# A change to a kernel

A Trainium2 kernel in raw Bass for eight cores. Each change is traced through the code before it is run; then its result is given, and at the end why.

## The inputs

From the reference program:

~~~python
kernel_name = 'mk_prb_d1_jaxref_1024_3732dc'
def setup_inputs(seed: int = 0):
    np.random.seed(seed)
    _w = jnp.asarray
    def _L0_attn_setup():
        import jax, jax.numpy as jnp
        import numpy as np
        B, T, D, H = (4, 2048, 1024, 16)
        HD = D // H
        def l2_norm(x, eps=1e-12):
            return x / jnp.maximum(jnp.linalg.norm(x, axis=-1, keepdims=True), eps)
        key = jax.random.key(seed)
        ks = jax.random.split(key, 11)
        std = 0.02
        w = lambda k, shape: jax.random.normal(k, shape, jnp.float32) * std
        return dict(x=jax.random.normal(ks[0], (B, T, D), jnp.float32), Wq=w(ks[1], (D, D)), Wk=w(ks[2], (D, D)), Wv=w(ks[3], (D, D)), Wgamma=w(ks[4], (D, H)), Wf1=w(ks[5], (D, HD)), Wf2=w(ks[6], (HD, D)), Wog1=w(ks[7], (D, HD)), Wog2=w(ks[8], (HD, D)), norm_w=jnp.ones((D,), jnp.float32), Wo=w(ks[9], (D, D)))
    _L0_attn_in = _L0_attn_setup()
    def _L0_ffn_setup():
        import jax, jax.numpy as jnp
        import numpy as np
        D_IN, D_HID = (1024, 4096)
        def _ternary(key, shape):
            return jax.random.randint(key, shape, -1, 2).astype(jnp.float32)
        def _tlin(x, w, s):
            return jnp.einsum('bsi,oi->bso', x, w) * s
        key = jax.random.key(seed)
        ks = jax.random.split(key, 12)
        inv = lambda fan: 1.0 / np.sqrt(fan).astype(np.float32)
        return {'x': jax.random.normal(ks[0], (4, 2048, D_IN), dtype=jnp.float32), 'w1_w': _ternary(ks[1], (D_HID, D_IN)), 'w1_s': jax.random.uniform(ks[2], (D_HID,), dtype=jnp.float32) * inv(D_IN), 'w2_w': _ternary(ks[3], (D_HID, D_IN)), 'w2_s': jax.random.uniform(ks[4], (D_HID,), dtype=jnp.float32) * inv(D_IN), 'h1_w': _ternary(ks[5], (D_HID, D_HID)), 'h1_s': jax.random.uniform(ks[6], (D_HID,), dtype=jnp.float32) * inv(D_HID), 'h2_w': _ternary(ks[7], (D_HID, D_HID)), 'h2_s': jax.random.uniform(ks[8], (D_HID,), dtype=jnp.float32) * inv(D_HID), 'w3_w': _ternary(ks[9], (D_IN, D_HID)), 'w3_s': jax.random.uniform(ks[10], (D_IN,), dtype=jnp.float32) * inv(D_HID)}
    _L0_ffn_in = _L0_ffn_setup()
    _d = {
        "L0_attn_x": _L0_attn_in["x"],
        "L0_attn_Wq": _L0_attn_in["Wq"],
        "L0_attn_Wk": _L0_attn_in["Wk"],
        "L0_attn_Wv": _L0_attn_in["Wv"],
        "L0_attn_Wgamma": _L0_attn_in["Wgamma"],
        "L0_attn_Wf1": _L0_attn_in["Wf1"],
        "L0_attn_Wf2": _L0_attn_in["Wf2"],
        "L0_attn_Wog1": _L0_attn_in["Wog1"],
        "L0_attn_Wog2": _L0_attn_in["Wog2"],
        "L0_attn_norm_w": _L0_attn_in["norm_w"],
        "L0_attn_Wo": _L0_attn_in["Wo"],
        "L0_ffn_w1_w": _L0_ffn_in["w1_w"],
        "L0_ffn_w1_s": _L0_ffn_in["w1_s"],
        "L0_ffn_w2_w": _L0_ffn_in["w2_w"],
        "L0_ffn_w2_s": _L0_ffn_in["w2_s"],
        "L0_ffn_h1_w": _L0_ffn_in["h1_w"],
        "L0_ffn_h1_s": _L0_ffn_in["h1_s"],
        "L0_ffn_h2_w": _L0_ffn_in["h2_w"],
        "L0_ffn_h2_s": _L0_ffn_in["h2_s"],
        "L0_ffn_w3_w": _L0_ffn_in["w3_w"],
        "L0_ffn_w3_s": _L0_ffn_in["w3_s"],
    }
    _x0 = _d["L0_attn_x"]
    _d["L0_attn_x"] = jax.random.normal(jax.random.fold_in(jax.random.key(seed), 1), (8, 4096, 1024), dtype=_x0.dtype)
    del _x0
    return _d
~~~

## The kernel

This version passes the check below. Parts that the changes do not touch are left out, as marked.

~~~python
import numpy as np
import ml_dtypes
import concourse.bass as bass
import concourse.mybir as mybir
from concourse.bass_utils import run_bass_kernel_spmd
from contextlib import ExitStack
BF16 = mybir.dt.bfloat16
F32 = mybir.dt.float32
AF = mybir.ActivationFunctionType
ALU = mybir.AluOpType
AX = mybir.AxisListType
BND = ml_dtypes.bfloat16
T, D, NH, HD, CH = 4096, 1024, 16, 64, 64
BT = 1024
NB = T // BT
NT = T // 128
SBK = 16
def _tile_ocp(w):
    din, dout = w.shape
    dc, oc = din // 128, dout // 128
    return np.ascontiguousarray(
        w.reshape(dc, 128, oc, 128).transpose(2, 1, 0, 3).reshape(oc, 128, dc * 128))
def host_prepare(inputs):
    g = lambda n: np.ascontiguousarray(np.asarray(inputs[n], dtype=np.float32))
    cm = {}
# ... lines 26 to 32 left out
    for nm, k in (("s1", "L0_ffn_w1_s"), ("s2", "L0_ffn_w2_s"),
                  ("sh1", "L0_ffn_h1_s"), ("sh2", "L0_ffn_h2_s"),
                  ("s3", "L0_ffn_w3_s")):
        cm[nm] = np.ascontiguousarray(g(k).reshape(-1, 128).T)
    by_half = np.arange(1024).reshape(8, 2, 64).transpose(1, 0, 2).reshape(-1)
    for nm, k in (("wq", "L0_attn_Wq"), ("wk", "L0_attn_Wk")):
        cm[nm] = np.ascontiguousarray(g(k).reshape(8, 128, 1024))
# ... lines 40 to 44 left out
    f1og1 = np.concatenate([g("L0_attn_Wf1"), g("L0_attn_Wog1")], axis=1)
    cm["f1og1"] = np.ascontiguousarray(f1og1.reshape(8, 128, 128).transpose(1, 0, 2).reshape(128, 1024))
    cm["f2og2"] = np.ascontiguousarray(np.concatenate([g("L0_attn_Wf2"), g("L0_attn_Wog2")[:, by_half]], axis=0))
    cm["actc"] = np.tile(np.array([[1e-5, 1.0, 4e-5, 0.0]], np.float32), (128, 1))
    su = np.triu(np.ones((CH, CH), np.float32), 1)
    iu = np.triu(np.ones((CH, CH), np.float32), 0)
    cm["mask"] = np.ascontiguousarray(
        np.concatenate([np.concatenate([su, iu], 1)] * 2, 0)).astype(BND)
    lc = np.zeros((128, 128), np.float32)
    lc[0:64, 0:64] = iu
# ... lines 55 to 63 stand in the diff
def declare_io(nc):
    d = {}
    def di(name, shape, dtype, kind="ExternalInput"):
        d[name] = nc.dram_tensor(name, list(shape), dtype, kind=kind).ap()
    di("x", (T, D), F32)
    di("xT", (D, T), F32)
    for nm in ("wq", "wk", "wv"):
# ... lines 71 to 76 left out
    di("h2t", (32, 128, 4096), F32)
    di("w3t", (8, 128, 4096), F32)
    di("wot", (8, 128, 1024), F32)
    for nm, n in (("s1", 32), ("s2", 32), ("sh1", 32), ("sh2", 32), ("s3", 8), ("nw", 8)):
        di(nm, (128, n), F32)
    di("actc", (128, 4), F32)
# ... lines 83 to 89 stand in the diff
        di(nm, (32, 128, T), BF16, kind="Internal")
    di("pd", (64, 2, 64, 8, 64), BF16, kind="Internal")
    for nm in ("nd", "ed"):
        di(nm, (64, 16, 64, 64), BF16, kind="Internal")
    di("fmd", (NT, 128, 2048), BF16, kind="Internal")
    di("vd", (64, 2, 64, 512), BF16, kind="Internal")
# ... lines 96 to 101 left out
    for tk in range(NT):
# ... lines 103 to 109 left out
def build_program():
    nc = bass.Bass("TRN2", target_bir_lowering=False)
    io = declare_io(nc)
    stack = ExitStack()
    PRE, PLACE, TAIL = unit_places()
# ... lines 115 to 117 left out
    def sem(name):
        return stack.enter_context(nc.semaphore("s_" + name))
    def sem2(name):
        return [sem(name + "0"), sem(name + "1")]
    def sem3(name):
        return [sem(name + "0"), sem(name + "1"), sem(name + "2")]
    def sem4(name):
        return [sem(name + "%d" % i) for i in range(4)]
    def sb(name, shape, dtype, st):
        return st.enter_context(nc.sbuf_tensor(name, shape, dtype))
    with stack:
        lcum = sb("c_lcum", [128, 128], BF16, stack)
# ... lines 130 to 136 stand in the diff
        sh1c = sb("c_sh1", [128, 32], F32, stack)
        sh2c = sb("c_sh2", [128, 32], F32, stack)
        s3c = sb("c_s3", [128, 8], F32, stack)
        nwc = sb("c_nw", [128, 8], F32, stack)
        f2og2 = sb("c_f2og2", [128, 1024], BF16, stack)
# ... lines 142 to 148 stand in the diff
        b45 = stack.enter_context(nc.psum_tensor("b45", [128, 1024], F32))
        b67 = stack.enter_context(nc.psum_tensor("b67", [128, 1024], F32))
        with ExitStack() as st:
# ... lines 152 to 154 left out
            pack = [sb("pack%d" % i, [128, 3072], BF16, st) for i in range(2)]
            gkb = sb("gkb", [128, 1024], BF16, st)
            em = sb("em", [128, 1024], BF16, st)
# ... lines 158 to 175 stand in the diff
            rst = sb("rst", [128, 2], F32, st)
            tg = sb("tg", [128, 16], F32, st)
            gp = sb("gp", [128, 16], F32, st)
            ss = sb("ss", [128, 16], F32, st)
            rn = sb("rn", [128, 16], F32, st)
        HB = [sb("HB%d" % i, [128, 32 * BT], BF16, stack) for i in range(2)]
# ... lines 182 to 206 left out
        xy = [hst[0][:].bitcast(F32), hst[1][:].bitcast(F32), xy2[:], f2og2[:].bitcast(F32)]
        hds = (io["hd1"], io["hd2"], io["hd3"])
        E_STORES = 8 * SBK
        s_const, s_pw, s_wqkv = sem("const"), sem("pw"), sem3("wqkv")
# ... lines 211 to 217 stand in the diff
        s_gm, s_ga, s_gp, s_v, s_vc, s_vs = (
            sem("gm"), sem("ga"), sem("gp"), sem("v"), sem("vc"), sem2("vs"))
        s_gk, s_abs, s_ez, s_ln1, s_mn, s_gkb = (
            sem("gk"), sem("abs"), sem("ez"), sem("ln1"), sem("mn"), sem("gkb"))
# ... lines 222 to 232 stand in the diff
            sem("ma"), sem("m1"), sem("B"), sem("um"), sem("U"), sem("ku"), sem("pu"), sem("sa"), sem("S"),
            sem2("gmv"), sem("kt"))
        s_og, s_th, s_g, s_gb, s_gv, s_gl, s_gr, s_on, s_os = (
            sem("og"), sem("th"), sem("g"), sem("gb"), sem("gv"), sem("gl"), sem("gr"), sem("on"), sem("os"))
        s_wo, s_wn, s_ol = sem("wo"), sem("wn"), sem3("ol")
        s_fF, s_fW, s_fx, s_y1, s_y, s_ys = (
            sem("fF"), sem("fW"), sem4("fx"), sem("y1"), sem("y"), sem4("ys"))
# ... lines 240 to 242 left out
        def pe_unit(e, nu, both=True):
            b, u = nu // 64, nu % 64
            oc, ts = unit_ot(nu)
            slot, bk = nu // 4, nu % 2
# ... lines 247 to 256 left out
            for dc in range(8):
                mm = e.matmul(dn01[:, bk * 512:bk * 512 + 512], r[:, w + dc * 128:w + dc * 128 + 128],
# ... lines 259 to 263 left out
        def pe_unit_b(e, nu):
            b, u = nu // 64, nu % 64
            oc, ts = unit_ot(nu)
            bk = nu % 2
# ... lines 268 to 271 left out
            for dc in range(8):
                mm = e.matmul(b23[:, bk * 512:bk * 512 + 512], r[:, w + dc * 128:w + dc * 128 + 128],
                              xn[b % 2][:, dc, ts * 512:ts * 512 + 512], start=(dc == 0), stop=(dc == 7))
            mm.then_inc(s_l1b, 1)
        def pe_proj(e, tk, kind):
            b, c0 = tk // 8, (tk % 8) * 128
            for hf in range(2):
                for dc in range(8):
                    mm = e.matmul(b45[:, hf * 512:hf * 512 + 512], xn[b % 2][:, dc, c0:c0 + 128],
                                  wqkv[:, kind, dc, hf * 512:hf * 512 + 512], start=(dc == 0), stop=(dc == 7))
            return mm
        def pe_xnt(e, j):
            P = b45 if j >= 8 or j % 2 == 0 else b67
            e.wait_ge(s_xnm, j + 1)
            if 2 <= j < 8:
                e.wait_ge(s_xe, j - 1)
            for dc in range(8):
                mm = e.matmul(P[:, dc * 128:dc * 128 + 128], xnt_of(j)[:, dc * 128:dc * 128 + 128], ident[:],
                              start=True, stop=True)
            mm.then_inc(s_xT, 1)
        def pe_pack(e, tk, kind):
            if kind == 0:
                e.wait_ge(s_kb, tk + 1)
            if kind == 1:
                e.wait_ge(s_fk, tk + 1)
                e.wait_ge(s_ab, tk + 1)
            if kind == 2:
                e.wait_ge(s_fa, tk + 1)
                e.wait_ge(s_pk, tk + 1)
            for p in range(8):
                m = kind * 1024 + p * 128
# ... lines 303 to 312 stand in the diff
            F = fm[tk % 2]
            for pl in range(4):
                p = half * 4 + pl
                for hp in range(2):
                    r0 = hp * 64
                    o0 = hp * 512 + pl * 128
                    for c in range(2):
                        mm = e.matmul(b67[c * 64:c * 64 + 64, o0:o0 + 128], F[r0:r0 + 64, p, c * 64:c * 64 + 64],
                                      F[r0:r0 + 64, 8 + p:24:8, c * 64:c * 64 + 64],
                                      start=True, stop=True, tile_position=(r0, c * 64), skip_group_check=True)
            mm.then_inc(s_ap, 1)
        def tensor_p1(e):
            e.wait_ge(s_id, SBK)
            for j in range(4):
                pe_xnt(e, j)
            for nu in PRE[0:2]:
                pe_unit(e, nu)
            for j in range(4, 8):
# ... lines 331 to 337 stand in the diff
                    e.wait_ge(s_xe, 8 * (b + 1))
                if tk:
                    e.wait_ge(s_ep, tk)
# ... lines 341 to 346 left out
                if tk % 4 == 0:
                    if tk == 0:
                        e.wait_ge(s_pw, 3 * SBK)
                    for dc in range(8):
                        mm = e.matmul(b67[:, 0:512], f1og1[:, dc * 128:dc * 128 + 128],
                                      xn[b % 2][:, dc, c0:c0 + 512], start=(dc == 0), stop=(dc == 7))
                    mm.then_inc(s_z, 1)
                for dc in range(8):
# ... lines 355 to 368 stand in the diff
                    e.wait_ge(s_wqkv[1], 8 * SBK)
                pe_proj(e, tk, 1).then_inc(s_k, 1)
# ... lines 371 to 386 left out
                for hf in range(2):
                    mm = e.matmul(b45[:, hf * 512:hf * 512 + 512], zog[0:64, tk * 128:tk * 128 + 128],
# ... lines 389 to 406 left out
                e.wait_ge(s_gkb, tk + 1)
                if tk + 8 < NT:
                    e.wait_ge(s_xe, tk + 9)
                for hf in range(2):
                    mm = e.matmul(b45[:, hf * 512:hf * 512 + 512], lcum[:], gkb[:, hf * 512:hf * 512 + 512],
                                  start=True, stop=True)
                mm.then_inc(s_c1, 1)
                if tk:
                    e.wait_ge(s_ape, 2 * tk)
                else:
                    e.wait_ge(s_ga, 1)
                for hf in range(2):
                    mm = e.matmul(b67[:, hf * 512:hf * 512 + 512], lcum2[:], gkb[:, hf * 512:hf * 512 + 512],
                                  start=True, stop=True)
                mm.then_inc(s_c2, 1)
                for nu in PLACE[tk, 6]:
                    pe_unit(e, nu)
            for k, nu in enumerate(TAIL):
# ... lines 425 to 433 stand in the diff
                if k == 4:
                    pe_pack(e, NT - 1, 2)
                if k == 5:
                    e.wait_ge(s_fq, NT)
                    pe_ap(e, NT - 1, 0)
# ... lines 439 to 444 stand in the diff
            slot, n, bk = 64 + Gd // 2, k * 4 + blk, Gd % 2
            if half == 0:
                if ts == 0:
                    e.wait_ge(s_wl[slot % 3], SBK * (slot // 3 + 1))
                if G % 64 == 0:
                    e.wait_ge(s_hl[n % 2], 32 * SBK * (n // 2 + 1))
                if Gd < 2:
                    e.wait_ge(s_l1t, 256)
                else:
                    e.wait_ge(s_hg, Gd - 1)
            for dc in range(half * 16, half * 16 + 16):
                mm = e.matmul(dn01[:, bk * 512:bk * 512 + 512], ring[slot % 3][:, dc * 128:dc * 128 + 128],
                              HB[(n + 1) % 2][:, dc * BT + ts * 512:dc * BT + ts * 512 + 512],
                              start=(dc == 0), stop=(dc == 31))
            if half == 1:
                mm.then_inc(s_hm, 1)
# ... lines 461 to 464 left out
        def pe_chain(e, c, pos):
            tk, cp = c // 2, c % 2
            tb = tk % 2
            if pos == 0:
# ... lines 469 to 476 left out
                for p in range(8):
                    for hp in range(2):
# ... lines 479 to 483 left out
                        mm = e.matmul(b23[o0:o0 + 64, 512 + p * 64:512 + p * 64 + 64],
                                      fmr[tb][r0:r0 + 64, 8 + p, cp * 64:cp * 64 + 64], Sst[r0:r0 + 64, p * 64:p * 64 + 64],
                                      start=(p == 0), stop=False, tile_position=(r0, o0), skip_group_check=True)
                mm.then_inc(s_m1, 1)
            if pos == 2:
                e.wait_ge(s_B, c + 1)
                if c == 0:
                    e.wait_ge(s_em, NT)
                    e.wait_ge(s_ep, NT)
                else:
                    e.wait_ge(s_U, c)
                for p in range(8):
                    for hp in range(2):
                        r0 = hp * 64
                        mm = e.matmul(b45[r0:r0 + 64, p * 64:p * 64 + 64], er[tb][r0:r0 + 64, cp, p, :],
                                      Bsb[r0:r0 + 64, p * 64:p * 64 + 64],
                                      start=True, stop=True, tile_position=(r0, r0), skip_group_check=True)
                mm.then_inc(s_um, 1)
# ... lines 502 to 508 stand in the diff
                        o0 = 64 - r0
                        e.matmul(b67[r0:r0 + 64, p * 64:p * 64 + 64], kr[tb][r0:r0 + 64, cp, p * 64:p * 64 + 64],
                                 Usb[r0:r0 + 64, p * 64:p * 64 + 64],
                                 start=True, stop=True, tile_position=(r0, r0), skip_group_check=True)
                        mm = e.matmul(b23[o0:o0 + 64, 512 + p * 64:512 + p * 64 + 64], pr[tb][r0:r0 + 64, cp, p, :],
                                      Usb[r0:r0 + 64, p * 64:p * 64 + 64],
                                      start=False, stop=True, tile_position=(r0, o0), skip_group_check=True)
                mm.then_inc(s_pu, 1)
                if c:
                    e.wait_ge(s_th, c)
                for hp in range(2):
                    o0 = 64 - hp * 64
                    mm = e.matmul(b45[o0:o0 + 64, 512:1024], zog[64:128, c * 64:c * 64 + 64],
                                  f2og2[64:128, hp * 512:hp * 512 + 512],
                                  start=True, stop=True, tile_position=(64, o0), skip_group_check=True)
                mm.then_inc(s_og, 1)
        def pe_ot(e, tk, hf):
# ... lines 526 to 529 left out
            for i in range(4):
                m = hf * 512 + i * 128
                mm = e.matmul(b67[:, 512 + i * 128:640 + i * 128], gt[tk % 2][:, m:m + 128], ident[:],
# ... lines 533 to 546 left out
        def tensor_p4(e):
# ... lines 548 to 551 left out
            for m in range(32):
                blk, oc = m // 8, m % 8
# ... lines 554 to 556 left out
                if oc == 0:
                    e.wait_ge(s_hl[n % 2], 32 * SBK * (n // 2 + 1))
                for ts in range(2):
                    if m >= 2:
                        e.wait_ge(s_y, 2 * (m - 2) + ts + 1)
                    for dc in range(32):
                        mm = e.matmul(pf[:, ts * 512:ts * 512 + 512], ring[slot % 3][:, dc * 128:dc * 128 + 128],
                                      HB[(n + 1) % 2][:, dc * BT + ts * 512:dc * BT + ts * 512 + 512],
                                      start=(dc == 0), stop=(dc == 31))
                    mm.then_inc(s_fF, 1)
                if m == 0:
                    e.wait_ge(s_wn, 8)
                for ts in range(2):
# ... lines 570 to 572 left out
                    for dc in range(8):
                        mm = e.matmul(pw[:, ts * 512:ts * 512 + 512], wo[:, oc, dc * 128:dc * 128 + 128],
                                      oln[hh % 3][:, dc, :], start=(dc == 0), stop=(dc == 7))
                    mm.then_inc(s_fW, 1)
            for s in s_ys:
# ... lines 578 to 590 stand in the diff
                e.wait_ge(s_mv, j)
            e.bn_stats(st6[:, 0:6], x[:, 0:512]).then_inc(s_bn, 1)
            e.bn_stats(st6[:, 6:12], x[:, 512:1024]).then_inc(s_bn, 1)
            e.wait_ge(s_bn, 2 * (j + 1))
            if j >= 2:
                e.wait_ge(s_xnm, j - 1)
            e.bn_aggr(mv[:, (j % 2) * 2:(j % 2) * 2 + 2], st6[:]).then_inc(s_mv, 1)
        def dve_ln_norm(e, j):
# ... lines 599 to 602 left out
            e.tensor_scalar(xnt_of(j)[:], xb_of(j)[:], mv[:, (j % 2) * 2:(j % 2) * 2 + 1],
                            rst[:, j % 2:j % 2 + 1], op0=ALU.subtract, op1=ALU.mult).then_inc(s_xnm, 1)
        def dve_unit(e, nu):
            oc, ts = unit_ot(nu)
# ... lines 607 to 615 stand in the diff
            e.wait_ge(s_ap, n + 1)
            if half == 0 and tk:
                e.wait_ge(s_ns, 12 * SBK * tk)
            e.tensor_tensor(npt[:, half].rearrange("p a h t -> p h a t"),
                            b67[:].rearrange("p (h a t) -> p h a t", h=8, a=2),
                            mask[:].rearrange("p (a t) -> p a t", a=2).unsqueeze(1).broadcast_to((128, 8, 2, 64)),
                            op=ALU.mult).then_inc(s_ape, 1)
        def dve_fm(e, tk, kind):
            pb = tk % 2
            e.wait_ge(s_pT, 3 * tk + kind + 1)
            if kind == 2 and tk >= 2:
                e.wait_ge(s_fs[pb], SBK * (tk // 2))
            e.tensor_copy(fm[pb][:, kind * 8:kind * 8 + 8, :].rearrange("p a b -> p (a b)"),
                          b67[:]).then_inc(s_fk if kind == 0 else s_fq, 1)
        def vector_p1(e):
            for j in range(9):
                if j < 8:
# ... lines 633 to 644 stand in the diff
                if j < NT:
                    dve_ln_stats(e, j)
                for nu in PLACE[tk, 0]:
                    dve_unit(e, nu)
# ... lines 649 to 653 left out
                e.reduce_sum(ss[:], h16(ksq[:]), axis=AX.X).then_inc(s_ss, 1)
# ... lines 655 to 660 left out
                if tk:
                    e.wait_ge(s_eg, tk)
# ... lines 663 to 799 left out
        def vector_p4(e):
# ... lines 801 to 805 left out
            for n in range(64):
                m, ts = n // 2, n % 2
                oc = m % 8
# ... lines 809 to 816 left out
                e.tensor_tensor(b, b, pw[:, ts * 512:ts * 512 + 512], op=ALU.add).then_inc(s_y, 1)
        def act_rstd(e, j):
            r = rst[:, j % 2:j % 2 + 1]
            e.wait_ge(s_mv, j + 1)
            e.activation(r, mv[:, (j % 2) * 2 + 1:(j % 2) * 2 + 2], AF.Ln, bias=actc[:, 0:1]).then_inc(s_lnr, 1)
            e.wait_ge(s_lnr, j + 1)
            e.activation(r, r, AF.Exp, scale=-0.5).then_inc(s_rs, 1)
        def act_xe(e, j):
            P = b45 if j >= 8 or j % 2 == 0 else b67
# ... lines 826 to 835 stand in the diff
            if tk >= 2:
                e.wait_ge(s_fs[pb], SBK * (tk // 2))
            e.copy(fm[pb][:, 8:16, :].rearrange("p a b -> p (a b)"), b67[:]).then_inc(s_fa, 1)
        def act_unit(e, nu):
            oc, bk = unit_ot(nu)[0], nu % 2
            e.wait_ge(s_l1a, nu + 1)
            if nu >= 2:
                e.wait_ge(s_l1h, nu - 1)
# ... lines 844 to 870 stand in the diff
                e.wait_ge(s_q, tk + 1)
                if tk >= 2:
                    e.wait_ge(s_pk, tk - 1)
                e.activation(qb[pb][:], b45[:], AF.Silu).then_inc(s_qa, 1)
                if tk % 4 == 0:
                    e.wait_ge(s_z, tk // 4 + 1)
# ... lines 877 to 887 stand in the diff
                if tk >= 2:
                    e.wait_ge(s_kn, tk - 1)
                e.activation(kb[pb][:], b45[:], AF.Silu).then_inc(s_ka, 1)
# ... lines 891 to 896 stand in the diff
                if tk:
                    act_fa(e, tk - 1)
                for nu in PLACE[tk, 2]:
                    act_unit(e, nu)
                e.wait_ge(s_gk, tk + 1)
                if tk:
                    e.wait_ge(s_gkb, tk)
                e.activation(za[:], b45[:], AF.Abs).then_inc(s_abs, 1)
                e.wait_ge(s_abs, tk + 1)
                e.activation(za[:], za[:], AF.Exp, scale=-1.0).then_inc(s_ez, 1)
                e.wait_ge(s_ez, tk + 1)
                e.activation(za[:], za[:], AF.Ln, bias=actc[:, 1:2]).then_inc(s_ln1, 1)
# ... lines 909 to 911 left out
                if tk:
                    e.wait_ge(s_kn, tk)
# ... lines 914 to 920 left out
                for k in (4, 5):
                    for nu in PLACE[tk, k]:
                        act_unit(e, nu)
# ... lines 924 to 929 stand in the diff
                e.activation(em[:], b45[:], AF.Exp, scale=-1.0).then_inc(s_em, 1)
                e.wait_ge(s_c2, tk + 1)
                if tk:
                    e.wait_ge(s_ab, tk)
                e.activation(ea[:], b67[:], AF.Exp).then_inc(s_ea, 1)
                for nu in PLACE[tk, 6]:
                    act_unit(e, nu)
            for k, nu in enumerate(TAIL):
                if k == 0:
                    e.wait_ge(s_v, NT)
# ... lines 940 to 962 stand in the diff
                if Gd % 2:
                    act_hstore(e, Gd)
                J, ts = Gd // 2, Gd % 2
                g, q = J // 14, J % 14
                if g < 8 and q in (11, 12):
# ... lines 968 to 970 left out
                    e.copy(N[:, c:c + 1024], E[:, c:c + 1024]).then_inc(s_e16, 1)
        def act_chain(e, c, pos):
            tk, cp = c // 2, c % 2
            if pos == 2:
                e.wait_ge(s_um, c + 1)
                e.copy(Usb[:], b45[:, 0:512]).then_inc(s_U, 1)
# ... lines 977 to 1007 left out
        def slot_free(e, n):
# ... lines 1009 to 1013 left out
            elif m < 320:
                e.wait_ge(s_hm, 2 * (m - 63))
            else:
                e.wait_ge(s_fF, 2 * (m - 319))
        def slot_load(e, n):
# ... lines 1019 to 1025 left out
            else:
                src = io["w3t"][(n - 320) % 8]
            e.dma_start(out=ring[n % 3][:], in_=src).then_inc(s_wl[n % 3], SBK)
        def gpsimd_all(e):
            slot_load(e, 0)
# ... lines 1031 to 1038 stand in the diff
            e.dma_start(out=wgam[:], in_=io["wgam"][:]).then_inc(s_pw, SBK)
            e.wait_ge(s_xnm, 8)
            for kind, nm in enumerate(("wq", "wk", "wv")):
                for dc in range(8):
                    e.dma_start(out=wqkv[:, kind, dc, :], in_=io[nm][dc]).then_inc(s_wqkv[kind], SBK)
                for n in ((3,), (4,), (5,))[kind]:
                    slot_load(e, n)
            for n in range(6, 352):
# ... lines 1047 to 1049 left out
                if 311 <= n < 319:
                    e.dma_start(out=wo[:, n - 311, :], in_=io["wot"][n - 311]).then_inc(s_wo, SBK)
                slot_load(e, n)
# ... lines 1053 to 1065 stand in the diff
                    e.wait_ge(s_fF, 16 * (n - 9))
            for dc in range(d0, d1):
                e.dma_start(out=HB[(n + 1) % 2][:, dc * BT:dc * BT + BT],
                            in_=hds[k][dc, :, blk * BT:blk * BT + BT]).then_inc(s_hl[n % 2], SBK)
# ... lines 1070 to 1073 left out
        def sp_xload(e, j):
            e.wait_ge(s_xnm, j - 1)
            e.dma_start(out=xb[j % 2][:], in_=io["x"][j * 128:j * 128 + 128, :]).then_inc(s_xl[j % 2], SBK)
        def sp_kd(e, tk):
            pb = tk % 2
            e.wait_ge(s_kt, tk + 1)
# ... lines 1080 to 1085 stand in the diff
            e.wait_ge(s_fq, tk + 1)
            e.dma_start(out=io["fmd"][tk], in_=fm[pb][:, 8:24, :].rearrange("p a b -> p (a b)")).then_inc(s_fs[pb], SBK)
        def sp_npt(e, tk):
            e.wait_ge(s_ape, 2 * (tk + 1))
            for c in range(2):
                for hf in range(2):
                    e.dma_start(out=io["pd"][2 * tk + c, :, :, hf * 4:hf * 4 + 4, :].rearrange("h s p t -> s h (p t)"),
                                in_=npt[c * 64:c * 64 + 64, hf, 1].rearrange("s (h p) t -> s h (p t)", h=2)
                                ).then_inc(s_ns, SBK)
                    for hp in range(2):
                        u = hp * 8 + hf * 4
# ... lines 1097 to 1103 stand in the diff
            sp_xload(e, 9)
            sp_units(e, PRE)
            for tk in range(NT):
                pb, j = tk % 2, tk + 10
# ... lines 1108 to 1113 stand in the diff
                e.wait_ge(s_vc, tk + 1)
                for c in range(2):
                    e.dma_start(out=io["vd"][2 * tk + c].rearrange("h s w -> s h w"),
# ... lines 1117 to 1122 left out
                    sp_npt(e, tk - 1)
                for k in (5, 6):
# ... lines 1125 to 1137 stand in the diff
                        e.wait_ge(s, v)
        def sp_nload(e, g):
            if g:
                e.wait_ge(s_es, SBK * g)
            e.dma_start(out=N[:], in_=io["nd"][8 * g:8 * g + 8].rearrange("c u s t -> (c u) (s t)")).then_inc(s_nl, SBK)
        def sp_estore(e, g):
            e.wait_ge(s_e16, 4 * (g + 1))
            e.dma_start(out=io["ed"][8 * g:8 * g + 8].rearrange("c u s t -> (c u) (s t)"), in_=N[:]).then_inc(s_es, SBK)
        def sp_records(e, tk):
# ... lines 1147 to 1150 left out
            for dst, src in ((fmr[tb][:].rearrange("p a b -> p (a b)"), io["fmd"][tk]),
# ... lines 1152 to 1155 left out
                e.dma_start(out=dst, in_=src).then_inc(s_rr[tb], SBK)
            for c in range(2):
                for hp in range(2):
                    e.dma_start(out=er[tb][hp * 64:hp * 64 + 64, c],
                                in_=io["ed"][2 * tk + c, hp * 8:hp * 8 + 8].rearrange("p s t -> s p t")
                                ).then_inc(s_rr[tb], SBK)
        def sync_p2(e):
            e.wait_ge(s_l1b, 256)
# ... lines 1164 to 1170 stand in the diff
                    sp_nload(e, g)
                if oc < 16:
                    dma_hload(e, blk + 1, 2 * oc, 2 * oc + 2)
# ... lines 1174 to 1179 left out
        def sync_p3(e):
            for h in range(512):
# ... lines 1182 to 1187 left out
                J = h // 4
                blk, oc = J // 32, J % 32
# ... lines 1190 to 1216 left out
        def sp_fx(e, n):
            m, ts = n // 2, n % 2
            blk, oc = m // 8, m % 8
            if n >= 4:
                e.wait_ge(s_ys[n % 4], SBK * (n // 4))
# ... lines 1222 to 1229 stand in the diff
                m, ts = n // 2, n % 2
                blk, oc = m // 8, m % 8
                d = 4 * (n % 16)
                if blk < 3 and d < 32:
                    dma_hload(e, 9 + blk, d, d + 4)
# ... lines 1235 to 1241 left out
                e.dma_start(out=io["y"][oc, :, t0:t0 + 512], in_=xy[n % 4]).then_inc(s_ys[n % 4], SBK)
# ... lines 1243 to 1272 left out
def kernel(**inputs):
    cm, xs = host_prepare(inputs)
# ... lines 1275 to 1287 left out
~~~

## The check

Each version is built for the chip and then run in the instruction-level simulator with its race detector on. The run must end, and the outputs must be finite and agree with the reference within bounds. A version can fail by a data race, a semaphore race, a deadlock, NaN or inf, wrong values, a read of memory that it has not written, or a refusal by the build. The simulator fills memory that was never written with NaN and refuses most reads of bytes that still belong to an earlier tile.

## Change 1, to the kernel above

~~~diff
--- before.py
+++ after.py
@@ -55,9 +55,6 @@
     lc[64:128, 64:128] = iu
     cm["lcum"] = lc.astype(BND)
     cm["ident"] = np.eye(128).astype(BND)
-    sel = np.zeros((128, 2), np.float32)
-    sel[63, 0] = sel[127, 1] = 1.0
-    cm["sel"] = sel.astype(BND)
     cm["lcum2"] = (lc + np.eye(128, dtype=np.float32)).astype(BND)
     xs = [np.ascontiguousarray(np.asarray(inputs["L0_attn_x"][b], np.float32)) for b in range(8)]
     return cm, xs
@@ -83,7 +80,6 @@
     di("mask", (128, 128), BF16)
     di("lcum", (128, 128), BF16)
     di("ident", (128, 128), BF16)
-    di("sel", (128, 2), BF16)
     di("lcum2", (128, 128), BF16)
     di("y", (8, 128, T), F32, kind="ExternalOutput")
     for nm in ("hd1", "hd2", "hd3"):
@@ -130,7 +126,6 @@
         lcum2 = sb("c_lcum2", [128, 128], BF16, stack)
         mask = sb("c_mask", [128, 128], BF16, stack)
         ident = sb("c_ident", [128, 128], BF16, stack)
-        sel = sb("c_sel", [128, 2], BF16, stack)
         actc = sb("c_actc", [128, 4], F32, stack)
         s1c = sb("c_s1", [128, 32], F32, stack)
         s2c = sb("c_s2", [128, 32], F32, stack)
@@ -142,7 +137,7 @@
         zog = sb("zog", [128, T], BF16, stack)
         dec = sb("dec", [128, 64, 8], BF16, stack)
         tsl = [sb("tsl%d" % i, [128, 512], BF16, stack) for i in range(2)]
-        hst = [sb("hst%d" % i, [128, BT], BF16, stack) for i in range(2)]
+        hst = [sb("hst%d" % i, [128, BT], BF16, stack) for i in range(3)]
         ring = [sb("ring%d" % i, [128, 4096], BF16, stack) for i in range(3)]
         dn01 = stack.enter_context(nc.psum_tensor("dn01", [128, 1024], F32))
         b23 = stack.enter_context(nc.psum_tensor("b23", [128, 1024], F32))
@@ -158,18 +153,19 @@
             ep = sb("ep", [128, 1024], BF16, st)
             ea = sb("ea", [128, 1024], BF16, st)
             za = sb("za", [128, 1024], F32, st)
-            mn = sb("mn", [128, 1024], F32, st)
             ksq = sb("ksq", [128, 1024], F32, st)
+            mn = ksq
             kn = sb("kn", [128, 1024], F32, st)
             xb = [sb("xb%d" % i, [128, 1024], F32, st) for i in range(2)]
             xnt = [sb("xnt%d" % i, [128, 1024], BF16, st) for i in range(2)]
             kt = [sb("kt%d" % i, [128, 1024], BF16, st) for i in range(2)]
+            decr = sb("decr", [64, 1024], BF16, st)
+            f1og1 = sb("c_f1og1", [128, 1024], BF16, st)
             wqkv = sb("wqkv", [128, 3, 8, 1024], BF16, st)
             xn0 = sb("xn0", [128, 8, BT], BF16, st)
             xn = [xn0, sb("xn1", [128, 8, BT], BF16, st)]
             fm = [sb("fm%d" % i, [128, 24, 128], BF16, st) for i in range(2)]
             npt = sb("npt", [128, 2, 2, 8, 64], BF16, st)
-            f1og1 = sb("c_f1og1", [128, 1024], BF16, st)
             wgam = sb("c_wgam", [128, 128], BF16, st)
             st6 = sb("st6", [128, 12], F32, st)
             mv = sb("mv", [128, 4], F32, st)
@@ -211,7 +207,7 @@
         s_wl = sem3("wl")
         s_xl, s_bn, s_mv, s_lnr, s_rs, s_xnm, s_xT = (
             sem2("xl"), sem("bn"), sem("mv"), sem("lnr"), sem("rs"), sem("xnm"), sem("xt"))
-        s_id, s_xp, s_actc = sem("id"), [sem("xp%d" % i) for i in range(6)], sem("actc")
+        s_id, s_xp, s_actc = sem("id"), [sem("xp%d" % i) for i in range(8)], sem("actc")
         s_z, s_zc, s_q, s_qa, s_k, s_ka, s_ksq = (
             sem("z"), sem("zc"), sem("q"), sem("qa"), sem("k"), sem("ka"), sem("ksq"))
         s_ss, s_ssm, s_rl, s_rn, s_kn = sem("ss"), sem("ssm"), sem("rl"), sem("rn"), sem("kn")
@@ -222,11 +218,11 @@
         s_c1, s_c2, s_ep, s_em, s_ea = sem("c1"), sem("c2"), sem("ep"), sem("em"), sem("ea")
         s_kb, s_eg, s_ab, s_pk = sem("kb"), sem("eg"), sem("ab"), sem("pk")
         s_xe, s_pT, s_fk, s_fa, s_fq = sem("xe"), sem("pT"), sem("fk"), sem("fa"), sem("fq")
-        s_dm, s_dc, s_ks, s_fs = sem("dm"), sem("dc"), sem2("ks"), sem2("fs")
+        s_dr, s_dm, s_dc, s_ks, s_fs = sem("dr"), sem("dm"), sem("dc"), sem2("ks"), sem2("fs")
         s_oT, s_oe = sem("oT"), sem("oe")
         s_ap, s_ape, s_ns = sem("ap"), sem("ape"), sem("ns")
         s_l1a, s_l1b, s_l1t, s_l1h = sem("l1a"), sem("l1b"), sem("l1t"), sem("l1h")
-        s_hs, s_hl, s_hm, s_hg = sem2("hs"), sem2("hl"), sem("hm"), sem("hg")
+        s_hs, s_hl, s_hm, s_hg = sem3("hs"), sem2("hl"), sem("hm"), sem("hg")
         s_nl, s_inv, s_e16, s_es = sem("nl"), sem("inv"), sem("e16"), sem("es")
         s_rr, s_bi = sem2("rr"), sem("bi")
         s_ma, s_m1, s_B, s_um, s_U, s_ku, s_pu, s_sa, s_S, s_gm2, s_kt = (
@@ -303,10 +299,11 @@
                 mm = e.matmul(b67[:, p * 128:p * 128 + 128], pack[tk % 2][:, m:m + 128], ident[:],
                               start=True, stop=True)
             mm.then_inc(s_pT, 1)
-        def pe_dec(e, tk):
-            e.wait_ge(s_ep, tk + 1)
+        def pe_dec(e):
+            e.wait_ge(s_dr, 2 * SBK * NT)
+            e.wait_ge(s_ape, 2 * NT)
             for p in range(8):
-                mm = e.matmul(b67[:, 528 + 2 * p:530 + 2 * p], ep[:, p * 128:p * 128 + 128], sel[:],
+                mm = e.matmul(b67[:, p * 64:p * 64 + 64], decr[:, p * 128:p * 128 + 128], ident[0:64, 0:64],
                               start=True, stop=True, skip_group_check=True)
             mm.then_inc(s_dm, 1)
         def pe_ap(e, tk, half):
@@ -331,7 +328,7 @@
                 pe_xnt(e, j)
             for nu in PRE[2:]:
                 pe_unit(e, nu)
-            e.wait_ge(s_const, 10 * SBK)
+            e.wait_ge(s_const, 9 * SBK)
             for tk in range(NT):
                 b, c0 = tk // 8, (tk % 8) * 128
                 if tk % 8 == 0:
@@ -355,14 +352,11 @@
                     mm = e.matmul(b67[:, 512:528], xn[b % 2][:, dc, c0:c0 + 128], wgam[:, dc * 16:dc * 16 + 16],
                                   start=(dc == 0), stop=(dc == 7))
                 mm.then_inc(s_gm, 1)
-                if tk:
-                    pe_dec(e, tk - 1)
                 for nu in PLACE[tk, 0]:
                     pe_unit(e, nu)
                 if tk:
                     e.wait_ge(s_zc, tk // 4 + 1)
                     e.wait_ge(s_ga, tk + 1)
-                    e.wait_ge(s_dc, tk)
                     pe_pack(e, tk - 1, 0)
                 e.wait_ge(s_qa, tk + 1)
                 if tk == 0:
@@ -425,9 +419,7 @@
                 pe_unit(e, nu)
                 if k == 1:
                     e.wait_ge(s_ea, NT)
-                    pe_dec(e, NT - 1)
                 if k == 2:
-                    e.wait_ge(s_dc, NT)
                     pe_pack(e, NT - 1, 0)
                 if k == 3:
                     pe_pack(e, NT - 1, 1)
@@ -439,6 +431,8 @@
                 if k == 6:
                     e.wait_ge(s_ape, 2 * NT - 1)
                     pe_ap(e, NT - 1, 1)
+                if k == 9:
+                    pe_dec(e)
         def pe_half_group(e, Gd, half):
             k, G = Gd // 256, Gd % 256
             blk, ts = G // 64, G % 2
@@ -502,7 +496,7 @@
             if pos == 4:
                 e.wait_ge(s_U, c + 1)
                 if c == 0:
-                    e.wait_ge(s_ape, 2 * NT)
+                    e.wait_ge(s_dc, 1)
                 for p in range(8):
                     for hp in range(2):
                         r0 = hp * 64
@@ -578,13 +572,15 @@
                 e.wait_ge(s, 16 * SBK)
         h16 = lambda ap: ap.rearrange("p (h j) -> p h j", h=16)
         def xb_of(j):
-            return xb[j % 2] if j >= 6 else (xb[0], xb[1], za, mn, ksq, kn)[j]
+            if j >= 8:
+                return xb[j % 2]
+            return (xb[0], xb[1], za, ksq, kn, npt[:].rearrange("p a b c d -> p (a b c d)").bitcast(F32), pack[0][:, 0:2048].bitcast(F32), pack[1][:, 0:2048].bitcast(F32))[j]
         def xnt_of(j):
             return xnt[j % 2] if j >= 6 else (xnt[0], xnt[1], em, ep, ea, gkb)[j]
         def dve_ln_stats(e, j):
             x = xb_of(j)
             if j < 8:
-                e.wait_ge(s_xp[j % 6], SBK * (j // 6 + 1))
+                e.wait_ge(s_xp[j], SBK)
             else:
                 e.wait_ge(s_xl[j % 2], SBK * (j // 2 - 3))
             if j:
@@ -607,9 +603,9 @@
             bk, O = nu % 2, (nu // 64) * 32 + oc
             e.wait_ge(s_l1b, nu + 1)
             e.wait_ge(s_l1t, nu + 1)
-            if ts == 0 and O >= 2:
-                e.wait_ge(s_hs[O % 2], SBK * (O // 2))
-            e.scalar_tensor_tensor(hst[O % 2][:, ts * 512:ts * 512 + 512], b23[:, bk * 512:bk * 512 + 512],
+            if ts == 0 and O >= 3:
+                e.wait_ge(s_hs[O % 3], SBK * (O // 3))
+            e.scalar_tensor_tensor(hst[O % 3][:, ts * 512:ts * 512 + 512], b23[:, bk * 512:bk * 512 + 512],
                                    s2c[:, oc:oc + 1], tsl[bk][:], op0=ALU.mult, op1=ALU.mult).then_inc(s_l1h, 1)
         def dve_ape(e, tk, half):
             n = 2 * tk + half
@@ -633,12 +629,16 @@
                     dve_ln_stats(e, j)
                 if j:
                     dve_ln_norm(e, j - 1)
-            e.wait_ge(s_const, 10 * SBK)
+            e.wait_ge(s_const, 9 * SBK)
             for nu in PRE[0:2]:
                 dve_unit(e, nu)
+            for nu in PRE[2:8]:
+                dve_unit(e, nu)
             dve_ln_stats(e, 8)
+            for nu in PRE[8:10]:
+                dve_unit(e, nu)
             dve_ln_norm(e, 8)
-            for nu in PRE[2:]:
+            for nu in PRE[10:]:
                 dve_unit(e, nu)
             for tk in range(NT):
                 pb, j = tk % 2, tk + 9
@@ -826,10 +826,10 @@
             b, c0 = j // 8, (j % 8) * 128
             e.wait_ge(s_xT, j + 1)
             e.copy(xn[b % 2][:, :, c0:c0 + 128], P[:].rearrange("p (a b) -> p a b", a=8)).then_inc(s_xe, 1)
-        def act_dec(e, tk):
-            e.wait_ge(s_dm, tk + 1)
-            e.copy(dec[:, 2 * tk:2 * tk + 2, :].rearrange("q c p -> q p c"),
-                   b67[:, 528:544].rearrange("q (p c) -> q p c", c=2)).then_inc(s_dc, 1)
+        def act_dec(e):
+            e.wait_ge(s_dm, 1)
+            e.copy(dec[:].rearrange("q c p -> q p c"),
+                   b67[:, 0:512].rearrange("q (p c) -> q p c", c=64)).then_inc(s_dc, 1)
         def act_fa(e, tk):
             pb = tk % 2
             e.wait_ge(s_pT, 3 * tk + 2)
@@ -844,27 +844,26 @@
             e.activation(tsl[bk][:], dn01[:, bk * 512:bk * 512 + 512], AF.Silu,
                          scale=s1c[:, oc:oc + 1]).then_inc(s_l1t, 1)
         def act_xload(e, j):
-            e.dma_start(out=xb_of(j)[:], in_=io["x"][j * 128:j * 128 + 128, :]).then_inc(s_xp[j % 6], SBK)
+            e.dma_start(out=xb_of(j)[:], in_=io["x"][j * 128:j * 128 + 128, :]).then_inc(s_xp[j], SBK)
         def scalar_p1(e):
             e.dma_start(out=actc[:], in_=io["actc"][:]).then_inc(s_actc, SBK)
             e.dma_start(out=ident[:], in_=io["ident"][:]).then_inc(s_id, SBK)
-            for j in range(6):
+            for j in range(8):
                 act_xload(e, j)
             e.wait_ge(s_actc, SBK)
             for j in range(8):
                 act_rstd(e, j)
-                if j in (2, 3):
-                    e.wait_ge(s_xnm, j - 1)
-                    act_xload(e, j + 4)
                 if 0 < j < 5:
                     act_xe(e, j - 1)
-            e.wait_ge(s_const, 10 * SBK)
+            e.wait_ge(s_const, 9 * SBK)
             for nu in PRE[0:2]:
                 act_unit(e, nu)
             for j in range(4, 8):
                 act_xe(e, j)
+            for nu in PRE[2:10]:
+                act_unit(e, nu)
             act_rstd(e, 8)
-            for nu in PRE[2:]:
+            for nu in PRE[10:]:
                 act_unit(e, nu)
             for tk in range(NT):
                 pb, j = tk % 2, tk + 9
@@ -877,11 +876,8 @@
                     e.copy(zog[:, tk * 128:tk * 128 + 512], b67[:, 0:512]).then_inc(s_zc, 1)
                 e.wait_ge(s_gm, tk + 1)
                 if tk:
-                    e.wait_ge(s_dm, tk)
                     e.wait_ge(s_gp, tk)
                 e.activation(tg[:], b67[:, 512:528], AF.Tanh, scale=0.5).then_inc(s_ga, 1)
-                if tk:
-                    act_dec(e, tk - 1)
                 for nu in PLACE[tk, 0]:
                     act_unit(e, nu)
                 e.wait_ge(s_k, tk + 1)
@@ -891,6 +887,7 @@
                 e.wait_ge(s_ka, tk + 1)
                 if tk:
                     e.wait_ge(s_ss, tk)
+                    e.wait_ge(s_gkb, tk)
                 e.square(ksq[:], kb[pb][:]).then_inc(s_ksq, 1)
                 for nu in PLACE[tk, 1]:
                     act_unit(e, nu)
@@ -924,6 +921,7 @@
                 e.wait_ge(s_c1, tk + 1)
                 if tk:
                     e.wait_ge(s_pk, tk)
+                    e.wait_ge(s_dr, 2 * SBK * tk)
                 e.activation(ep[:], b45[:], AF.Exp).then_inc(s_ep, 1)
                 if tk:
                     e.wait_ge(s_kb, tk)
@@ -940,23 +938,23 @@
                 if k < 8:
                     dma_hload(e, 0, 4 * k, 4 * k + 4)
                 act_unit(e, nu)
-                if k == 1:
-                    act_dec(e, NT - 1)
                 if k == 3:
                     act_fa(e, NT - 1)
+                if k == 10:
+                    act_dec(e)
         def act_gelu(e, Gd):
             k, G = Gd // 256, Gd % 256
             oc, ts, bk = (G % 64) // 2, G % 2, Gd % 2
             O = 128 + Gd // 2
             e.wait_ge(s_hm, Gd + 1)
             if ts == 0:
-                e.wait_ge(s_hs[O % 2], SBK * (O // 2))
-            e.activation(hst[O % 2][:, ts * 512:ts * 512 + 512], dn01[:, bk * 512:bk * 512 + 512], AF.Gelu,
+                e.wait_ge(s_hs[O % 3], SBK * (O // 3))
+            e.activation(hst[O % 3][:, ts * 512:ts * 512 + 512], dn01[:, bk * 512:bk * 512 + 512], AF.Gelu,
                          scale=(sh1c if k == 0 else sh2c)[:, oc:oc + 1]).then_inc(s_hg, 1)
         def act_hstore(e, Gd):
             k, blk, oc, O = 1 + Gd // 256, (Gd % 256) // 64, (Gd % 64) // 2, 128 + Gd // 2
             e.wait_ge(s_hg, Gd + 1)
-            e.dma_start(out=hds[k][oc, :, blk * BT:blk * BT + BT], in_=hst[O % 2][:]).then_inc(s_hs[O % 2], SBK)
+            e.dma_start(out=hds[k][oc, :, blk * BT:blk * BT + BT], in_=hst[O % 3][:]).then_inc(s_hs[O % 3], SBK)
         def scalar_p2(e):
             for Gd in range(256):
                 act_gelu(e, Gd)
@@ -1031,8 +1029,8 @@
             for i in range(4):
                 e.wait_ge(s_xp[i], SBK)
             slot_load(e, 1)
-            for i, v in ((4, 1), (5, 1), (0, 2), (1, 2)):
-                e.wait_ge(s_xp[i], v * SBK)
+            for i in range(4, 8):
+                e.wait_ge(s_xp[i], SBK)
             slot_load(e, 2)
             e.dma_start(out=f1og1[:], in_=io["f1og1"][:]).then_inc(s_pw, SBK)
             e.dma_start(out=f2og2[:], in_=io["f2og2"][:]).then_inc(s_pw, SBK)
@@ -1053,13 +1051,13 @@
         def sp_hstore(e, O):
             blk, oc = O // 32, O % 32
             e.wait_ge(s_l1h, 2 * (O + 1) if O else 3)
-            e.dma_start(out=hds[0][oc, :, blk * BT:blk * BT + BT], in_=hst[O % 2][:]).then_inc(s_hs[O % 2], SBK)
+            e.dma_start(out=hds[0][oc, :, blk * BT:blk * BT + BT], in_=hst[O % 3][:]).then_inc(s_hs[O % 3], SBK)
         def dma_hload(e, n, d0, d1):
             k, blk = n // 4, n % 4
             if d0 == 0:
                 Oe = k * 128 + blk * 32 + 32
-                e.wait_ge(s_hs[0], SBK * (Oe // 2))
-                e.wait_ge(s_hs[1], SBK * (Oe // 2))
+                for i in range(3):
+                    e.wait_ge(s_hs[i], SBK * ((Oe - i + 2) // 3))
                 if 2 <= n < 10:
                     e.wait_ge(s_hm, 64 * (n - 1))
                 if n >= 10:
@@ -1080,6 +1078,11 @@
             for c in range(2):
                 e.dma_start(out=io["kd"][2 * tk + c].rearrange("h s w -> s h w"),
                             in_=kt[pb][c * 64:c * 64 + 64, :].rearrange("p (h w) -> p h w", h=2)).then_inc(s_ks[pb], SBK)
+        def sp_decr(e, tk):
+            e.wait_ge(s_ep, tk + 1)
+            for c in range(2):
+                e.dma_start(out=decr[2 * tk + c:2 * tk + c + 1, :],
+                            in_=ep[c * 64 + 63:c * 64 + 64, :]).then_inc(s_dr, SBK)
         def sp_fmd(e, tk):
             pb = tk % 2
             e.wait_ge(s_fa, tk + 1)
@@ -1097,7 +1100,7 @@
                         e.dma_start(out=io["nd"][2 * tk + c, u:u + 4].rearrange("u s t -> s u t"),
                                     in_=npt[c * 64:c * 64 + 64, hf, 0, hp * 4:hp * 4 + 4, :]).then_inc(s_ns, SBK)
         def sync_p1(e):
-            for nm, dst in (("mask", mask), ("lcum", lcum), ("lcum2", lcum2), ("sel", sel), ("nw", nwc),
+            for nm, dst in (("mask", mask), ("lcum", lcum), ("lcum2", lcum2), ("nw", nwc),
                             ("s1", s1c), ("s2", s2c), ("sh1", sh1c), ("sh2", sh2c), ("s3", s3c)):
                 e.dma_start(out=dst[:], in_=io[nm][:]).then_inc(s_const, SBK)
             sp_xload(e, 8)
@@ -1108,6 +1111,7 @@
                 if j < NT:
                     sp_xload(e, j)
                 if tk:
+                    sp_decr(e, tk - 1)
                     sp_kd(e, tk - 1)
                 sp_units(e, PLACE[tk, 0])
                 sp_units(e, PLACE[tk, 1])
@@ -1125,13 +1129,14 @@
                     sp_units(e, PLACE[tk, k])
             for k, nu in enumerate(TAIL):
                 if k == 2:
+                    sp_decr(e, NT - 1)
                     sp_kd(e, NT - 1)
                 sp_units(e, (nu,))
                 if k == 7:
                     sp_fmd(e, NT - 1)
                     sp_npt(e, NT - 1)
                 if k == 15:
-                    for s, v in ((s_kn, NT), (s_ab, NT), (s_pk, NT), (s_kb, NT), (s_eg, NT), (s_dm, NT),
+                    for s, v in ((s_kn, NT), (s_ab, NT), (s_pk, NT), (s_kb, NT), (s_eg, NT), (s_dm, 1),
                                  (s_gkb, NT), (s_c2, NT), (s_ss, NT), (s_ksq, NT), (s_xT, NT), (s_pT, 3 * NT),
                                  (s_vs[0], 32 * SBK), (s_vs[1], 32 * SBK),
                                  (s_ks[0], 32 * SBK), (s_ks[1], 32 * SBK), (s_kt, NT)):
@@ -1164,7 +1169,7 @@
             e.wait_ge(s_fs[0], 16 * SBK)
             e.wait_ge(s_fs[1], 16 * SBK)
             e.wait_ge(s_ns, 12 * SBK * NT)
-            e.wait_ge(s_dc, NT)
+            e.wait_ge(s_dc, 1)
             for J in range(128):
                 blk, oc, g, q = J // 32, J % 32, J // 14, J % 14
                 if g < 8 and q == 0:
@@ -1222,8 +1227,8 @@
             t0 = blk * BT + ts * 512
             e.dma_start(out=xy[n % 4], in_=io["xT"][oc * 128:oc * 128 + 128, t0:t0 + 512]).then_inc(s_fx[n % 4], SBK)
         def sync_p4(e):
-            e.wait_ge(s_hs[0], SBK * 192)
-            e.wait_ge(s_hs[1], SBK * 192)
+            for s in s_hs:
+                e.wait_ge(s, SBK * 128)
             for n in range(3):
                 sp_fx(e, n)
             for n in range(64):
~~~

### Trace

1. Hunks in order.
- `sel` is dropped from host, I/O and SBUF.
- `hst` goes from 2 to 3 slots.
- `mn` becomes an alias of `ksq`; `decr` [64,1024] bf16 is added; `f1og1` moves before `wqkv`.
- `s_xp` grows to 8, `s_dr` is new, `s_hs` becomes sem3.
- `pe_dec`/`act_dec` run once (TAIL k==9 / k==10), reading `decr` and using `b67` bank 0; the per-tk calls and their `s_dm`/`s_dc` waits go.
- The first `s_dc` consumers now wait for 1; `s_const` goes to 9.
- `xb_of` stages j=3..7 in `ksq`, `kn`, `npt`, `pack[0]`, `pack[1]`.
- The PRE order on VectorE and ScalarE is interleaved with LN tile 8.
- `square` gains `s_gkb`; `Exp` into `ep` gains `s_dr`; SP gains `sp_decr`.

2. Constants. The list is now mask, lcum, lcum2, nw, s1, s2, sh1, sh2, s3: nine DMAs. All three printed waits read `9 * SBK`. Closed.

3. Layout. `HB` is allocated after the `st` stack closes, so it overlays `st`, and `dma_hload(e, 0, ...)` fills `HB[1]` during TAIL. Does anything live move under `HB[1]`, at `st` offsets 65536 to 131072? Removed before `wqkv`: `mn`, 4096 bytes. Added before it: `decr` 2048 and `f1og1` 2048. The offset of `wqkv` is therefore unchanged, as are `xn0`, `xn1`, `fm` and `npt`; only `wgam` and the small tiles after it drop 2048. `decr` takes bytes before `wqkv`. The printed tiles before `wqkv` sum to 53248 and lines 152-154 are left out; what stands relative to `wqkv` has not moved, and `decr` sits directly below it, so it is not in the TAIL load as long as `wqkv` starts at or after the `HB[1]` start, which the passing layout's zero shift leaves as it was.

4. Correction to step 3: `stack` comes before `st`, and `hst` adds 2048 there, but `HB` and `st` both start after it, so relative offsets hold. Space in phase 1: -4096 +2048 +2048 and `sel` gone, so no growth. In phase 2 the permanent part grows by about 2 KiB; the tiles of lines 182 to 206 are left out, so that total cannot be formed.

5. `decr` against the later load of `HB[0]`: `sync_p2` waits `s_dc` 1 before its `dma_hload(e, blk + 1, ...)`. `s_dc` follows `s_dm`, which follows the matmuls that read `decr`, which follow all `s_dr`. Closed.

6. `sp_decr`. It waits `s_ep` tk+1, then copies rows 63 and 127 of `ep` into rows 2tk and 2tk+1. tk=0 gives rows 0,1; tk=15 gives 30,31; tk=31 gives 62,63, so all 64 rows are written. Is `ep` overwritten too early? ScalarE waits `s_dr >= 32*tk` before Exp of tk: at tk=1, 32, both DMAs of tk=0. Can later DMAs fill that count? `sp_decr(1)` waits for `s_ep` 2, signalled after that wait, so no. The Trainium skill's DMA page warns about shared semaphores; here only the full count of everything issued is awaited.

7. Deadlock through `s_dr`: at SP iteration tk, before `sp_decr(tk-1)`, stands `sp_xload(tk+10)`, waiting `s_xnm >= tk+9`, i.e. norm(tk+8). Norm(8) is before the loop, stats of tk+9 belong to iteration tk, so norm(tk+8) belongs to iteration tk-1. The preceding SP work (units, `sp_npt(tk-2)` and so on) also belongs to earlier iterations. ScalarE at Exp(tk) is past all it owes them. No cycle shows.

8. `pe_dec`. Stationary `decr[:, p*128:+128]` is [64,128], moving `ident[0:64,0:64]`, output [128,64] at columns p*64; eight fill 0:512, exactly one bank. Output[q,c] = decr[c, p*128+q]. `act_dec` reads `q (p c)` into `dec` as `q p c`, so dec[q,c,p] is `ep` of chunk c's last row, what `sel` picked. Each `start=True` clears bits and not data, and nothing accumulates, so the earlier columns stay (the PSUM page of the Trainium skill).

9. `b67` around it. Earlier readers: `wait_ge(s_ape, 2 * NT)` covers the last masks, which follow the last packs' copies via `s_fq`. Later writer: `pe_chain` pos 4 at c==0 now waits `s_dc` 1, which implies `s_ape` 2*NT. Between, `pe_half_group` writes `dn01`. PE at k==9 needs `dve_ape(NT-1, 1)`; its place in VectorE's TAIL is left out. SP at k==7 already blocks on that count in `sp_npt`, and `pe_ap(..., 1)` is issued at k==6. A cycle would need VectorE to hold it past unit TAIL[10]; no printed line shows that.

10. Removed waits. `pe_pack(tk-1, 0)` overwrites `b67`: its readers there are `zog` (`s_zc`) and tanh (`s_ga`), both still awaited. The Tanh's `s_dm` guarded against PE writing 528:544 of that bank; that writer is gone. `s_ep` for PE still stands at the loop head.

11. `mn = ksq`. In one tk: square writes, `reduce_sum` reads, then `mn` is written and read for `gkb`. Next square waits `s_ss` and `s_gkb` tk, which covers both reads. Is `mn(tk)` written after `reduce_sum(tk)`? Its line is left out; it needs the gate projection, and GpSimd cannot read PSUM, so it falls to VectorE or ScalarE if it reads `b45`. ScalarE reaches `s_gk` after the square and PE issues that projection after k's, so the natural order is after. The added `s_gkb` cannot hang: ScalarE's previous Exp awaited `s_c1`, which follows `s_gkb`.

12. X staging. `npt` holds 2*2*8*64 = 2048 bf16 = 1024 fp32; `pack` columns 0:2048 likewise, with row pitch 3072 bf16 = 1536 fp32. Each `s_xp[j]` counts once. First normal writers: `npt` by `dve_ape(0)`, `ksq` by square(0), both downstream of projections over `xn`, which need `s_xnm` 8. `sp_xload(8)` into `xb[0]` waits `s_xnm` 7, past norm(0).

13. PRE order. ScalarE does units up to PRE[9], then `act_rstd(8)`, needing `s_mv` 9. VectorE gives stats(8) after PRE[7]. ScalarE's unit 9 needs `s_l1h` 8, i.e. units 0 to 7, all before stats(8). VectorE's PRE[8:10] need `s_l1t` 10, done before the rstd; norm(8) then has its rstd. Slots: unit 6 (O=3) waits `s_hs[0]` 16, stored by SP after `sp_xload(9)`, which needs only `s_xnm` 8. No cycle.

14. `hst` counts. Before O, slot O%3 has O//3 stores: O=3 →1, O=128 (slot 2) → 42, namely 2,5,...,125. `dma_hload` at Oe=32: (34//3, 33//3, 32//3) = 11,11,10, sum 32. At the end 384/3 = 128, as `sync_p4` waits, before `xy` reuses slots 0 and 1.

15. Forecast. No printed line fails. The riskiest new access is the `ep` row DMA into `decr`, closed by `e.wait_ge(s_dr, 2 * SBK * tk)` and by `s_dc` before `HB[0]` is loaded. The remaining doubts are left-out lines: phase-2 space, the place of `mn`, and VectorE's TAIL. A pass is expected.

Verdict before the run: it passes the check (chance of passing: 83 in 100).

### Result

The version passed the check. It also gave the right result on a Trainium2 chip.

## Why change 1 passed

A near version failed with a data race:

~~~text
RaceCondition: Single-core race (core 0)
WRITE(HB1) without proper synchronization with prior op READ(xn1) which is PE instruction #8025, but this WRITE is only synchronized with PE instructions through #8024. The current op is SDMA packets on HWDGE queue of Activation (qActDynamicHW) engines 0,1,2,3,4,5,6,7,8,9,10,11,12,13,14,15 (#40 on engine 0).
Prior Instruction I-9334 :  PE Matmult out=[dt.float32@b23_set:[[1024, 128], [1, 512]]] in=[dt.bfloat16@xn1_set:[[8192, 128], [1, 512]], dt.bfloat16@ring1_set+3072:[[4096, 128], [1, 128]]] start_tensor_calc=True stop_tensor_calc=False tile_size=(128, 128) tile_position=(0, 0) 
[cut]
~~~

From that version to this one:

~~~diff
--- before.py
+++ after.py
@@ -160,4 +160,6 @@
             xnt = [sb("xnt%d" % i, [128, 1024], BF16, st) for i in range(2)]
             kt = [sb("kt%d" % i, [128, 1024], BF16, st) for i in range(2)]
+            decr = sb("decr", [64, 1024], BF16, st)
+            f1og1 = sb("c_f1og1", [128, 1024], BF16, st)
             wqkv = sb("wqkv", [128, 3, 8, 1024], BF16, st)
             xn0 = sb("xn0", [128, 8, BT], BF16, st)
@@ -165,7 +167,5 @@
             fm = [sb("fm%d" % i, [128, 24, 128], BF16, st) for i in range(2)]
             npt = sb("npt", [128, 2, 2, 8, 64], BF16, st)
-            f1og1 = sb("c_f1og1", [128, 1024], BF16, st)
             wgam = sb("c_wgam", [128, 128], BF16, st)
-            decr = sb("decr", [64, 1024], BF16, st)
             st6 = sb("st6", [128, 12], F32, st)
             mv = sb("mv", [128, 4], F32, st)
~~~

`HB` is allocated after the `st` stack closes, so it overlays the phase 1 tiles. During TAIL, ScalarE already issues `dma_hload(e, 0, 4 * k, 4 * k + 4)` into `HB[1]`, while the PE still reads `xn[1]` for the last block's units. `HB[1]` covers `st` bytes 65536 to 131072.

Making `mn = ksq` removes 4096 bytes below `wqkv`. The lines that keep the layout are `decr = sb("decr", [64, 1024], BF16, st)` and `f1og1 = sb("c_f1og1", [128, 1024], BF16, st)`, now placed before `wqkv`. At 2048 bytes each they restore the 4096, so `wqkv`, `xn0` and `xn1` stay where the passing kernel had them relative to `HB`.

The near version put both tiles after `npt`, so `xn1` sat 4096 bytes lower. Its message reports `WRITE(HB1)` from the Activation queue against a PE `READ(xn1)` into `b23`, printed with no offset on `xn1`, which is its `dc` 0 slice. `xn1` and `HB1` did not collide in the kernel before the change, so a 4096-byte slide can push only the first 4096 bytes of `xn1` under `HB1`, and that slice lies there. Only the position of these two tiles differs between the versions.

The rule, from the message, is that a write needs an ordering with every earlier read of the same bytes. Here it is met by disjoint addresses.

The trace in hindsight. The forecast was right. Step 3 decided it: it asked what sits under `HB[1]` and found 4096 bytes removed and 4096 added below `wqkv`, so `xn1` did not move.

Step 3 has two faults. The phrase "`decr` sits directly below it" is false: `f1og1` lies directly below `wqkv`, and `decr` lies below `f1og1`. Its condition for `decr`, that `wqkv` starts "at or after the `HB[1]` start", points the wrong way: the further `wqkv` starts past that point, the more of what lies below it falls under `HB[1]`. `decr` ends 2048 bytes below `wqkv`, so it is clear of the TAIL load only if `wqkv` starts no more than 2048 bytes past the start of `HB[1]`. Lines 152 to 154, which fix that start, are left out; `pe_dec` reads `decr` after those loads are issued, and the pass reports no race there.

Step 15 names as riskiest "the `ep` row DMA into `decr`". The near run shows the risk was the placement of `xn1` against `HB1`.

Steps 4, 9, 11 and 13 leaned on left-out lines: the phase 2 space, VectorE's TAIL order, the writer of `mn`, and `unit_ot`. The pass settles that the build fits and that no deadlock or race was found there.

To carry over. When a tile is removed from a region that a later buffer overlays and fills early, recompute the offsets of the tiles still being read at that time, and check where each new tile is placed in the allocation order.
